# A change to a kernel

A Trainium2 kernel in raw Bass. Each change is traced through the code before it is run; then its result is given, and at the end why.

## The inputs

From the reference program:

~~~python
kernel_name = 'mk_conv_preact_d1_conv_nhwc256_5d8b51'
_drawn_inputs = setup_inputs
def setup_inputs(seed: int = 0):
    np.random.seed(seed)
    _w = jnp.asarray
    def _rec_inputs():
        import jax
        import jax.numpy as jnp
        _gk = jax.random.key(seed)
        x = -0.0003929 + 0.9999 * jax.random.normal(jax.random.fold_in(_gk, 1), (2, 128, 256, 256), jnp.float32)
        return x
    x = _rec_inputs()
    def _L0_conv_setup():
        import jax, jax.numpy as jnp
        import numpy as np
        NUM_HEADS = 4
        key = jax.random.key(seed)
        ks = jax.random.split(key, 5)
        B, T, F, C = (2, 128, 256, 256)
        s = 1.0 / np.sqrt(C)
        return {'x': jax.random.normal(ks[0], (B, T, F, C), jnp.float32), 'w_in': jax.random.normal(ks[1], (3 * C, C), jnp.float32) * s, 'b_in': jax.random.normal(ks[2], (3 * C,), jnp.float32) * 0.01, 'w_out': jax.random.normal(ks[3], (C, C), jnp.float32) * s, 'b_out': jax.random.normal(ks[4], (C,), jnp.float32) * 0.01, 'band': 16}
    _L0_conv_all = _L0_conv_setup()
    _L0_conv_in = {k: v for k, v in _L0_conv_all.items() if k in ('w_in', 'b_in', 'w_out', 'b_out', )}
    del _L0_conv_all
    return {
        "x": x,
        "L0_conv_w_in": _L0_conv_in["w_in"],
        "L0_conv_b_in": _L0_conv_in["b_in"],
        "L0_conv_w_out": _L0_conv_in["w_out"],
        "L0_conv_b_out": _L0_conv_in["b_out"],
    }
def setup_inputs(seed=0):
    import zlib
    import numpy as np
    out = dict(_drawn_inputs(seed))
    spreads = {}
    factors = {'L0_conv_b_in': 4.876, 'L0_conv_b_out': 6.043}
    for name, (base, spread) in spreads.items():
        noise = np.random.default_rng([zlib.crc32(name.encode()), seed]).standard_normal(out[name].shape)
        drawn = base * np.exp(spread * noise) if base else spread * noise
        out[name] = jnp.asarray(drawn.astype(out[name].dtype))
    for name, factor in factors.items():
        out[name] = (out[name] * factor).astype(out[name].dtype)
    return out
~~~

## The kernel

This version passes the check below.

~~~python
from contextlib import ExitStack
import numpy as np
import concourse.bass as bass
from concourse import mybir
from concourse.alu_op_type import AluOpType as ALU
F32 = mybir.dt.float32
F32R = mybir.dt.float32r
ACT = mybir.ActivationFunctionType
AX_X = mybir.AxisListType.X
P = 128
HEADS = 4
BAND = 16
GROUPS = 32
EPS = 1e-5
MASKED = -1e30
QB = 32
KB = 64
TOGETHER = 2
BODY = 2
STAT_RING = 4
CHUNK = 4
def block_order(ring):
    return [(q0, q0) for half in range(2) for q0 in range(QB * half, ring, KB)]
def constants(seq):
    ring = TOGETHER * seq
    mask = np.full((P, ring // QB, KB), MASKED, np.float32)
    for blk, (q0, k0) in enumerate(block_order(ring)):
        q = (q0 + np.arange(QB)) % ring
        k = (k0 - BAND + np.arange(KB)) % ring
        keep = (np.abs(q[:, None] - k[None, :]) <= BAND) & (q[:, None] // seq == k[None, :] // seq)
        mask[:, blk][np.tile(keep, (HEADS, 1))] = 0.0
    unit = np.eye(P, dtype=np.float32)
    size = 2 * P // GROUPS
    average = np.kron(np.eye(GROUPS, dtype=np.float32), np.full((size // 2, size // 2), 1.0 / size, np.float32))
    spread = np.kron(np.eye(GROUPS, dtype=np.float32), np.ones((1, size // 2), np.float32))
    return mask.reshape(P, -1), unit, average, spread
class Pair:
    def __init__(self, fixed, turn=None):
        self.fixed, self.turn = fixed, turn
    def __add__(self, n):
        return Pair(self.fixed + n, self.turn)
    def __sub__(self, n):
        return self + -n
    def over(self, n):
        if self.turn is None:
            return self.fixed // n
        return self.turn * (BODY // n) + self.fixed // n
    def slot(self, n):
        return self.fixed % n
    def counts(self, per_pair=1):
        return (self.over(1) + 1) * per_pair
def banded_attention(nc, x, w_in_t, w_out_t, b_in_c, b_out_r, mask_d, unit_d, average_d, spread_d, out):
    B, R, SEQ, C = x.shape
    D = C // HEADS
    KH = C // P
    RING = TOGETHER * SEQ
    TT = RING // P
    NB = RING // QB
    HB = NB // 2
    W3 = 3 * C
    ROWS = B * R
    PAIRS = ROWS // TOGETHER
    HALF = R // TOGETHER
    QSCALE = float(D) ** -0.5
    assert (B, HEADS * QB, KH, TT, D, KB, RING) == (2, P, 2, 4, 64, 2 * QB, 512) and 2 * BAND == QB
    HALO = BAND
    BLOCKS = block_order(RING)
    GS = C // GROUPS
    CT = CHUNK * SEQ // P
    CHUNKS = R // CHUNK
    HG = GROUPS // KH
    EARLY = 8
    LOOP0, LOOP0_END = EARLY, HALF - EARLY
    LOOP1, LOOP1_END = HALF, PAIRS - BODY
    SUMS = HALF - EARLY
    MEET, COLUMNS, SPREAD, SCALE = SUMS + 1, SUMS + 2, SUMS + 3, SUMS + 4
    assert CHUNKS == 2 * EARLY // BODY + (LOOP0_END - LOOP0) // BODY and CHUNK == TOGETHER * BODY
    assert EARLY % BODY == (LOOP1_END - LOOP1) % BODY == 0 and R % (CHUNK * STAT_RING) == 0 and SCALE + 1 < HALF
    x_blocks = x.rearrange("b r s c -> (b r s) c").rearrange("(m n i) (f j k) -> f i m n j k", n=NB, i=QB, k=KH, j=QB)
    x_pairs = x.rearrange("b (n r) (t p) c -> p (b n) (r t) c", p=P, r=TOGETHER)
    out_pairs = out.rearrange("b (n r) (t p) c -> p (b n) (r t) c", p=P, r=TOGETHER)
    flat = x.rearrange("b r s c -> (b r s) c")
    x_chunks = flat.rearrange("(n p j) c -> p n j c", p=P, j=CT)
    with ExitStack() as ctx:
        def sb(name, shape, dt=F32):
            return ctx.enter_context(nc.sbuf_tensor(name, shape, dt))
        def psum(name, shape):
            return ctx.enter_context(nc.psum_tensor(name, shape, F32))
        def sem(name):
            return ctx.enter_context(nc.semaphore(name))
        unit = sb("unit", [P, P])
        average = sb("average", [P, P])
        spread = sb("spread", [GROUPS, P])
        lanes_mean = sb("lanes_mean", [P, P])
        mask = sb("mask", [P, NB * KB])
        b_in = sb("b_in", [P, W3 // P])
        bq = sb("bq", [P, KH])
        b_out = sb("b_out", [P, C])
        w_in = sb("w_in", [P, KH, W3])
        w_out = sb("w_out", [P, KH, C])
        w_scaled = sb("w_scaled", [P, KH, W3])
        w_hi = [sb(f"w_hi{b}", [P, KH, W3], F32R) for b in range(B)]
        w_lo = [sb(f"w_lo{b}", [P, KH, W3], F32R) for b in range(B)]
        wo_hi = sb("wo_hi", [P, KH, C], F32R)
        wo_lo = sb("wo_lo", [P, KH, C], F32R)
        stat_x = sb("stat_x", [P, STAT_RING, CT, C])
        nat_dev = stat_x[:, 0, 0:2 * GROUPS * CHUNKS // C].rearrange("p j c -> p (j c)").rearrange(
            "p (g n e) -> p g n e", g=GROUPS, e=2)
        moments = sb("moments", [P, KH, R // 2, 6])
        nat_x = sb("nat_x", [P, KH, CT, P])
        nat_moments = sb("nat_moments", [P, GROUPS, CHUNKS, 2, 3])
        nat_sum = sb("nat_sum", [P, GROUPS])
        nat_mean = sb("nat_mean", [P, GROUPS])
        nat_square = sb("nat_square", [P, GROUPS])
        nat_cols = sb("nat_cols", [GROUPS, 2])
        stat = sb("stat", [P, KH, 2])
        neg_mean = [sb(f"neg_mean{b}", [P, 1]) for b in range(B)]
        rstd = sb("rstd", [P, 1])
        variance = sb("variance", [P, 1])
        newton = sb("newton", [P, 1])
        t1 = sb("t1", [P, KH])
        t2 = sb("t2", [P, KH])
        scrap = sb("scrap", [P, 1])
        xr = sb("xr", [P, 2, NB, QB, KH])
        x_turn = sb("x_turn", [P, KH, RING])
        res = sb("res", [P, 2, TT, C])
        xT = sb("xT", [P, 2, 2, KH, HALO + RING], F32R)
        q_sb = sb("q_sb", [P, KH, NB, QB])
        k_sb = sb("k_sb", [P, KH, RING])
        v_even = sb("v_even", [P, 2, TT, C])
        v_odd = sb("v_odd", [P, 2, TT, C])
        score = sb("score", [P, NB, KB])
        peak = sb("peak", [P, NB])
        prob = sb("prob", [P, NB * KB])
        probT = sb("probT", [P, 2, TT, HEADS, 2, QB])
        total = sb("total", [P, NB])
        oT = sb("oT", [P, 2, KH, RING], F32R)
        ring_bank = [psum(f"ring{i}", [P, RING]) for i in range(4)]
        ps_s = psum("ps_s", [P, 2, HB, KB])
        ps_o = psum("ps_o", [P, KH, RING])
        small = ps_s[:, 0].rearrange("p a b -> p (a b)")
        first_in = sem("first_in")
        w_in_here = sem("w_in_here")
        late_in = sem("late_in")
        stat_in = [sem(f"stat_in{i}") for i in range(STAT_RING)]
        stat_turned = sem("stat_turned")
        stat_taken = sem("stat_taken")
        nat_in = [sem(f"nat_in{i}") for i in range(KH)]
        nat_taken = sem("nat_taken")
        fin_dve = sem("fin_dve")
        fin_pe = sem("fin_pe")
        fin_act = sem("fin_act")
        table_back = sem("table_back")
        w_made = sem("w_made")
        zeros_set = sem("zeros_set")
        wo_high_made = sem("wo_high_made")
        wo_split = sem("wo_split")
        bq_made = sem("bq_made")
        pe_idle = sem("pe_idle")
        pool_idle = sem("pool_idle")
        x_in = [sem(f"x_in{i}") for i in range(2)]
        res_in = [sem(f"res_in{i}") for i in range(2)]
        x_turned = sem("x_turned")
        xhi_made = sem("xhi_made")
        xlo_made = sem("xlo_made")
        res_made = sem("res_made")
        qk_done = sem("qk_done")
        k_kept = sem("k_kept")
        q_kept = sem("q_kept")
        x_wrapped = sem("x_wrapped")
        v_done = sem("v_done")
        v_kept = sem("v_kept")
        v_moved = [sem(f"v_moved{i}") for i in range(2)]
        s_done = sem("s_done")
        s_masked = sem("s_masked")
        peak_found = sem("peak_found")
        s_shifted = sem("s_shifted")
        exp_done = sem("exp_done")
        total_made = sem("total_made")
        total_inverted = sem("total_inverted")
        p_made = sem("p_made")
        p_turned = sem("p_turned")
        p_kept = sem("p_kept")
        o_done = sem("o_done")
        ohi_made = sem("ohi_made")
        olo_made = sem("olo_made")
        y_done = sem("y_done")
        y_kept = sem("y_kept")
        y_out = [sem(f"y_out{i}") for i in range(2)]
        FIRST, LATE = 4, 3
        MEANS, VARIANCES, DEVIATIONS = (3, 24), (7, 25), (11, 29)
        SUMMED, CENTRED, COPIED = 16, 21, 23
        READ_MEAN, READ_COLUMNS, READ_CHANNELS = 17, 23, 25
        W_PARTS = [slice(0, C), slice(C, 2 * C), slice(2 * C, W3)]
        X_LOADS = P // QB
        Q_OPS = KH
        P_OPS = 4
        block = ctx.enter_context(nc.Block())
        def main(eng, step, loop0_end=LOOP0_END, loop1_end=LOOP1_END):
            for t in range(LOOP0):
                step(Pair(t), 0)
            with eng.Fori(0, (loop0_end - LOOP0) // BODY) as turn:
                for k in range(BODY):
                    step(Pair(LOOP0 + k, turn), 0)
            for t in range(loop0_end, HALF):
                step(Pair(t), 0)
            with eng.Fori(0, (loop1_end - LOOP1) // BODY) as turn:
                for k in range(BODY):
                    step(Pair(LOOP1 + k, turn), 1)
            for t in range(loop1_end, PAIRS):
                step(Pair(t), 1)
        def quarter(h, s):
            return h ^ s
        def at_step(t, n):
            return t.turn is None and t.fixed == n
        def stand_alone(eng, idle, pair):
            if pair.turn is not None:
                eng.sem_inc(idle, 1)
        def exists(pair):
            return pair.turn is not None or 0 <= pair.fixed < PAIRS
        def batch_of(pair, b):
            return pair.fixed // HALF if pair.turn is None else b
        def later(pair):
            return pair.turn is not None or pair.fixed >= 0
        def nat_units(t, b):
            if b == 1:
                return []
            if t.turn is None and t.fixed < EARLY:
                return [(t.fixed, 0), (t.fixed, 1)]
            if t.turn is not None or t.fixed < SUMS:
                return [(t.over(BODY) + EARLY // BODY, t.fixed % BODY)]
            return []
        @block.sync
        def _(sp):
            for dst, src in ((unit, unit_d), (average, average_d), (b_in, b_in_c), (spread, spread_d)):
                sp.dma_start(dst[:], src).then_inc(first_in, 16)
            def load_stat(place, turn_no, wait):
                if wait is not None:
                    sp.wait_ge(stat_turned, wait)
                sp.dma_start(stat_x[:, place:place + 1], x_chunks[:, bass.ds(turn_no, 1)]).then_inc(stat_in[place], 16)
            for n in range(STAT_RING):
                load_stat(n, n, None)
            with sp.Fori(0, CHUNKS // STAT_RING - 1) as turn:
                for n in range(STAT_RING):
                    load_stat(n, turn * STAT_RING + STAT_RING + n, turn * (4 * STAT_RING) + 4 * (n + 1))
            def load_x(pair):
                if later(pair - 2):
                    sp.wait_ge(x_turned, (pair - 2).counts())
                at = pair.slot(2)
                for f in range(P // QB):
                    sp.dma_start(xr[QB * f:QB * (f + 1), at:at + 1], x_blocks[f, :, bass.ds(pair.over(1), 1)]
                                 ).then_inc(x_in[at], 16)
            def load_res(pair):
                at = pair.slot(2)
                if later(pair - 2):
                    sp.wait_ge(y_out[at], pair.over(2) * 16)
                sp.dma_start(res[:, at:at + 1], x_pairs[:, bass.ds(pair.over(1), 1)]).then_inc(res_in[at], 16)
            def load_nat(chunk, k):
                sp.dma_start(nat_x[:, k:k + 1], x_chunks[:, bass.ds(chunk + CHUNKS, 1), :, P * k:P * (k + 1)]
                             ).then_inc(nat_in[k], 16)
            def next_nat(t, b):
                for chunk, k in nat_units(t, b):
                    if t.turn is not None or chunk + 1 < CHUNKS:
                        sp.wait_ge(nat_taken, chunk * KH + k + 1)
                        load_nat(chunk + 1, k)
            load_x(Pair(0))
            sp.dma_start(w_in[:], w_in_t.rearrange("(p k) n -> p k n", p=P)).then_inc(w_in_here, 16)
            for dst, src in ((mask[:], mask_d), (b_out[:], b_out_r),
                             (w_out[:], w_out_t.rearrange("(k p) n -> p k n", p=P))):
                sp.dma_start(dst, src).then_inc(late_in, 16)
            for n in range(1, 3):
                load_x(Pair(n))
            for k in range(KH):
                load_nat(0, k)
            def step(t, b):
                if exists(t + 3):
                    load_x(t + 3)
                load_res(t)
                if exists(t + 1):
                    move_v(t + 1)
                if later(t - 1):
                    store(t - 1)
                next_nat(t, b)
            def store(pair):
                sp.wait_ge(y_kept, pair.counts(2))
                at = pair.slot(2)
                sp.dma_start(out_pairs[:, bass.ds(pair.over(1), 1)], res[:, at:at + 1]).then_inc(y_out[at], 16)
            def move_v(pair):
                sp.wait_ge(v_kept, pair.counts(2))
                if later(pair - 2):
                    sp.wait_ge(o_done, (pair - 2).counts())
                h = pair.slot(2)
                sp.dma_start(v_odd[0:P - QB, h], v_even[QB:P, h]).then_inc(v_moved[h], 16)
                sp.dma_start(v_odd[P - QB:P, h, 0:TT - 1], v_even[0:QB, h, 1:TT]).then_inc(v_moved[h], 16)
                sp.dma_start(v_odd[P - QB:P, h, TT - 1], v_even[0:QB, h, 0]).then_inc(v_moved[h], 16)
            move_v(Pair(0))
            main(sp, step, LOOP0_END - BODY, LOOP1_END - BODY)
            store(Pair(PAIRS - 1))
            for at in range(2):
                sp.wait_ge(y_out[at], 16 * (PAIRS // 2))
        @block.tensor
        def _(pe):
            def mm(o, l, r, start=True, stop=True):
                return pe.matmul(o, l, r, start=start, stop=stop)
            pe.wait_ge(first_in, 16 * FIRST)
            def turn_chunk(n, before):
                for bank in range(4):
                    k, u = bank // 2, bank % 2
                    if before is not None:
                        pe.wait_ge(stat_taken, before - 4 + bank + 1)
                    for j in range(4):
                        last = pe.transpose(ring_bank[bank][:, P * j:P * (j + 1)],
                                            stat_x[:, n, 4 * u + j].rearrange("p (l k) -> p k l", k=KH)[:, k], unit[:])
                    last.then_inc(stat_turned, 1)
            for n in range(STAT_RING):
                pe.wait_ge(stat_in[n], 16)
                turn_chunk(n, 4 * n if n else None)
            with pe.Fori(0, CHUNKS // STAT_RING - 1) as turn:
                for n in range(STAT_RING):
                    pe.wait_ge(stat_in[n], turn * 16 + 32)
                    turn_chunk(n, turn * (4 * STAT_RING) + 4 * (STAT_RING + n))
            def average_groups():
                pe.wait_ge(fin_dve, 2)
                for k in range(KH):
                    last = mm(small[:, 0:2], average[:], stat[:, k], start=k == 0, stop=k == KH - 1)
                last.then_inc(fin_pe, 1)
                pe.wait_ge(fin_dve, 5)
                for k in range(KH):
                    last = mm(small[:, 8:9], average[:], t2[:, k:k + 1], start=k == 0, stop=k == KH - 1)
                last.then_inc(fin_pe, 1)
            def average_lanes(t):
                if at_step(t, MEET):
                    pe.wait_ge(s_masked, t.counts())
                    pe.wait_ge(fin_dve, SUMMED)
                    mm(small[:, 0:GROUPS], lanes_mean[:], nat_sum[:]).then_inc(fin_pe, 1)
                if at_step(t, COLUMNS):
                    pe.wait_ge(s_masked, t.counts())
                    pe.wait_ge(fin_dve, CENTRED)
                    mm(small[0:GROUPS, 0:1], nat_mean[:], lanes_mean[:, 0:1])
                    mm(small[0:GROUPS, 1:2], nat_square[:], lanes_mean[:, 0:1]).then_inc(fin_pe, 1)
                if at_step(t, SPREAD):
                    pe.wait_ge(s_masked, t.counts())
                    pe.wait_ge(fin_dve, COPIED)
                    mm(small[:, 8:10], spread[:], nat_cols[:]).then_inc(fin_pe, 1)
            def three(o, l_hi, l_lo, r_hi, r_lo, k):
                mm(o, l_hi, r_hi, start=k == 0, stop=False)
                mm(o, l_hi, r_lo, start=False, stop=False)
                return mm(o, l_lo, r_hi, start=False, stop=k == KH - 1)
            def weights_split(pair, b, n):
                if pair.turn is None and pair.fixed % HALF == 0:
                    pe.wait_ge(fin_dve, DEVIATIONS[b] + n)
            def project_q(pair, b):
                weights_split(pair, b, 1)
                pe.wait_ge(xlo_made, pair.counts())
                for m in range(KH):
                    if at_step(pair, 0):
                        pe.wait_ge(stat_taken, 4 * CHUNKS - 3 + m)
                    elif at_step(pair, 1):
                        pe.wait_ge(v_kept, m + 1)
                    elif at_step(pair, 2):
                        pe.wait_ge(v_kept, 2 + m + 1)
                    else:
                        pe.wait_ge(y_kept, (pair - 3).over(1) * 2 + m + 1)
                    turned_product(pair, b, ring_bank[m], m, slice(HALO, HALO + RING))
            def project_k(pair, b):
                weights_split(pair, b, 2)
                pe.wait_ge(x_wrapped, pair.counts())
                for m in range(KH):
                    if at_step(pair, 0):
                        pe.wait_ge(stat_taken, 4 * CHUNKS - 3 + 2 + m)
                    elif at_step(pair, 1):
                        pe.wait_ge(k_kept, m + 1)
                    else:
                        pe.wait_ge(p_kept, (pair - 2).over(1) * P_OPS + P_OPS // 2 * (m + 1))
                    turned_product(pair, b, ring_bank[2 + m], KH + m, slice(0, RING))
            def turned_product(pair, b, bank, m, tokens):
                h = pair.slot(2)
                cols = slice(P * m, P * (m + 1))
                for k in range(KH):
                    last = three(bank[:], w_hi[b][:, k, cols], w_lo[b][:, k, cols],
                                 xT[:, h, 0, k, tokens], xT[:, h, 1, k, tokens], k)
                last.then_inc(qk_done, 1)
            def project_v(pair, b):
                h = pair.slot(2)
                weights_split(pair, b, 3)
                for u in range(2):
                    pe.wait_ge(q_kept, pair.over(1) * KH + u + 1)
                    for n in range(2):
                        t = 2 * u + n
                        cols = slice(P * t, P * (t + 1))
                        for k in range(KH):
                            last = three(ring_bank[u][:, C * n:C * (n + 1)], xT[:, h, 0, k, cols], xT[:, h, 1, k, cols],
                                         w_hi[b][:, k, 2 * C:], w_lo[b][:, k, 2 * C:], k)
                    last.then_inc(v_done, 1)
            def window(ap, start, size):
                if start + size <= RING:
                    return ap[:, start:start + size]
                n = RING - start
                assert n * 2 == size
                return ap.rearrange("p (a b) -> p a b", b=n)[:, ::-(RING // n - 1)]
            def scores(pair):
                pe.wait_ge(q_kept, pair.counts(Q_OPS))
                pe.wait_ge(k_kept, pair.counts(KH))
                if later(pair - 1):
                    pe.wait_ge(s_masked, (pair - 1).counts())
                for n, count in ((MEET, READ_MEAN), (COLUMNS, READ_COLUMNS), (SPREAD, READ_CHANNELS)):
                    if at_step(pair, n + 1):
                        pe.wait_ge(fin_dve, count)
                stand_alone(pe, pe_idle, pair)
                for blk in [HB * (n % 2) + n // 2 for n in range(NB)]:
                    q0, k0 = BLOCKS[blk]
                    s, e = blk // HB, blk % HB
                    for h in range(HEADS):
                        lanes = slice(D * (h % 2), D * (h % 2 + 1))
                        at = QB * quarter(h, s)
                        last = mm(ps_s[at:at + QB, s, e], q_sb[lanes, h // 2, q0 // QB],
                                  window(k_sb[lanes, h // 2], k0, KB))
                last.then_inc(s_done, 1)
            def turn_p(pair):
                pe.wait_ge(p_made, pair.counts())
                for s in range(2):
                    if exists(pair + 1):
                        pe.wait_ge(k_kept, (pair + 1).over(1) * KH + s + 1)
                    else:
                        pe.wait_ge(p_kept, pair.over(1) * P_OPS)
                    for i in range(TT):
                        at = HB * KB * s + P * i
                        last = pe.transpose(ring_bank[2 + s][:, P * i:P * (i + 1)], prob[:, at:at + P], unit[:])
                    last.then_inc(p_turned, 1)
            def weigh_v(pair):
                half = pair.slot(2)
                pe.wait_ge(p_kept, pair.counts(P_OPS))
                pe.wait_ge(v_moved[half], (pair.over(2) + 1) * 48)
                if later(pair - 1):
                    pe.wait_ge(olo_made, (pair - 1).counts(KH))
                stand_alone(pe, pe_idle, pair)
                for s, v in enumerate((v_even, v_odd)):
                    for i in range(TT):
                        for h in range(HEADS):
                            o = ps_o[D * (h % 2):D * (h % 2 + 1), h // 2].rearrange(
                                "p (i c s q) -> p i c s q", c=2, s=2, q=QB)
                            last = mm(o[:, i, :, s],
                                      v[:, half, i, D * h:D * (h + 1)],
                                      probT[:, s, i, quarter(h, s)])
                last.then_inc(o_done, 1)
            def project_out(pair):
                if at_step(pair, 0):
                    pe.wait_ge(wo_split, KH)
                pe.wait_ge(olo_made, pair.counts(KH))
                for u in range(2):
                    if exists(pair + 2):
                        pe.wait_ge(v_kept, (pair + 2).over(1) * 2 + u + 1)
                    else:
                        pe.wait_ge(y_kept, (pair - 1).over(1) * 2 + u + 1)
                    for n in range(2):
                        t = 2 * u + n
                        cols = slice(P * t, P * (t + 1))
                        for k in range(KH):
                            last = three(ring_bank[u][:, C * n:C * (n + 1)], oT[:, 0, k, cols], oT[:, 1, k, cols],
                                         wo_hi[:, k], wo_lo[:, k], k)
                    last.then_inc(y_done, 1)
            average_groups()
            project_q(Pair(0), 0)
            project_k(Pair(0), 0)
            project_v(Pair(0), 0)
            def step(t, b):
                scores(t)
                if later(t - 1):
                    weigh_v(t - 1)
                if exists(t + 1):
                    project_q(t + 1, batch_of(t + 1, b))
                    project_k(t + 1, batch_of(t + 1, b))
                    project_v(t + 1, batch_of(t + 1, b))
                average_lanes(t)
                turn_p(t)
                if later(t - 1):
                    project_out(t - 1)
            main(pe, step)
            weigh_v(Pair(PAIRS - 1))
            project_out(Pair(PAIRS - 1))
        @block.scalar
        def _(act):
            def deviations(b):
                act.wait_ge(fin_dve, VARIANCES[b])
                act.activation(rstd[:], variance[:], ACT.Sqrt).then_inc(fin_act, 1)
            def bring_table():
                act.activation(scrap[:], b_in[:, 0:1], ACT.Exp).then_inc(table_back, 1)
            def split_w(b, n):
                act.wait_ge(w_made, 3 * b + n + 1)
                act.activation(w_hi[b][:, :, W_PARTS[n]], w_scaled[:, :, W_PARTS[n]], ACT.Identity).then_inc(fin_act, 1)
            def x_high(pair, b):
                if pair.turn is None and pair.fixed % HALF == 0:
                    act.wait_ge(fin_dve, MEANS[b])
                if later(pair - 2):
                    act.wait_ge(v_done, (pair - 2).counts(2))
                act.wait_ge(x_turned, pair.counts())
                act.activation(xT[:, pair.slot(2), 0, :, HALO:], x_turn[:], ACT.Identity,
                               bias=neg_mean[b][:, 0:1]).then_inc(xhi_made, 1)
            def keep_k(pair):
                if later(pair - 1):
                    act.wait_ge(s_done, (pair - 1).counts())
                for m in range(KH):
                    act.wait_ge(qk_done, pair.over(1) * 4 + KH + m + 1)
                    act.activation(k_sb[:, m], ring_bank[2 + m][:], ACT.Identity,
                                   bias=b_in[:, KH + m:KH + m + 1]).then_inc(k_kept, 1)
            def keep_q(pair):
                if later(pair - 1):
                    act.wait_ge(s_done, (pair - 1).counts())
                for m in range(KH):
                    act.wait_ge(qk_done, pair.over(1) * 4 + m + 1)
                    act.activation(q_sb[:, m], ring_bank[m][:].rearrange("p (a b) -> p a b", b=QB),
                                   ACT.Identity, bias=bq[:, m:m + 1], scale=QSCALE).then_inc(q_kept, 1)
            def keep_v(pair):
                half = pair.slot(2)
                if later(pair - 2):
                    act.wait_ge(o_done, (pair - 2).counts())
                    act.wait_ge(v_moved[half], pair.over(2) * 48)
                for u in range(2):
                    act.wait_ge(v_done, pair.over(1) * 2 + u + 1)
                    act.activation(v_even[:, half, 2 * u:2 * u + 2],
                                   ring_bank[u][:].rearrange("p (t c) -> p t c", c=C), ACT.Identity).then_inc(v_kept, 1)
            def exponent(pair):
                act.wait_ge(s_shifted, pair.counts())
                if later(pair - 1):
                    act.wait_ge(p_turned, (pair - 1).counts(2))
                act.activation(prob[:], score[:].rearrange("p a b -> p (a b)"), ACT.Exp).then_inc(exp_done, 1)
            def keep_p(pair):
                if later(pair - 1):
                    act.wait_ge(o_done, (pair - 1).counts())
                for s in range(2):
                    act.wait_ge(p_turned, pair.over(1) * 2 + s + 1)
                    for c in range(2):
                        lanes = slice(KB * c, KB * (c + 1))
                        act.activation(probT[lanes, s, :, :, c],
                                       ring_bank[2 + s][lanes].rearrange("p (i h q) -> p i h q", h=HEADS, q=QB),
                                       ACT.Identity).then_inc(p_kept, 1)
            def o_high(pair):
                act.wait_ge(o_done, pair.counts())
                if later(pair - 1):
                    act.wait_ge(y_done, (pair - 1).counts(2))
                for k in range(KH):
                    act.activation(oT[:, 0, k], ps_o[:, k], ACT.Identity,
                                   bias=b_in[:, 2 * KH + k:2 * KH + k + 1]).then_inc(ohi_made, 1)
            act.wait_ge(first_in, 16 * FIRST)
            act.wait_ge(zeros_set, 2)
            act.activation(bq[:], b_in[:, 0:KH], ACT.Identity, scale=QSCALE).then_inc(bq_made, 1)
            act.wait_ge(bq_made, 1)
            x_high(Pair(0), 0)
            deviations(0)
            split_w(0, 0)
            split_w(0, 1)
            split_w(0, 2)
            bring_table()
            keep_q(Pair(0))
            keep_k(Pair(0))
            act.wait_ge(late_in, 16 * LATE)
            for k in range(KH):
                act.activation(wo_hi[:, k], w_out[:, k], ACT.Identity).then_inc(wo_high_made, 1)
            keep_v(Pair(0))
            x_high(Pair(1), 0)
            def step(t, b):
                if later(t - 1):
                    o_high(t - 1)
                exponent(t)
                if exists(t + 1):
                    keep_q(t + 1)
                    keep_k(t + 1)
                    keep_v(t + 1)
                if at_step(t, SPREAD):
                    deviations(1)
                    bring_table()
                if exists(t + 2):
                    x_high(t + 2, batch_of(t + 2, b))
                keep_p(t)
                if at_step(t, SCALE):
                    for n in range(3):
                        split_w(1, n)
            main(act, step)
            o_high(Pair(PAIRS - 1))
        @block.gpsimd
        def _(pool):
            pool.memset(lanes_mean[:], 1.0 / P).then_inc(zeros_set, 1)
            pool.memset(probT[:], 0.0).then_inc(zeros_set, 1)
            pool.wait_ge(late_in, 16 * LATE)
            def residual(pair):
                at = pair.slot(2)
                pool.wait_ge(res_in[at], (pair.over(2) + 1) * 16)
                pool.wait_ge(p_made, pair.counts())
                pool.tensor_tensor(res[:, at], res[:, at], b_out[:].unsqueeze(1).broadcast_to([P, TT, C]),
                                   ALU.add).then_inc(res_made, 1)
            def wrap_x(pair):
                pool.wait_ge(xlo_made, pair.counts())
                stand_alone(pool, pool_idle, pair)
                h = pair.slot(2)
                pool.tensor_copy(xT[:, h, :, :, 0:HALO], xT[:, h, :, :, RING:RING + HALO]).then_inc(x_wrapped, 1)
            wrap_x(Pair(0))
            def step(t, b):
                if exists(t + 1):
                    wrap_x(t + 1)
                residual(t)
            main(pool, step)
        @block.vector
        def _(dve):
            def take_stats(bank, k, pair_no):
                return dve.bn_stats(moments[:, k, bass.ds(pair_no, 1)].rearrange("p a s -> p (a s)"), bank)
            def take_nats(t, b):
                for chunk, k in nat_units(t, b):
                    dve.wait_ge(nat_in[k], (chunk + 1) * 16)
                    for g in range(HG):
                        last = dve.bn_stats(nat_moments[:, HG * k + g, bass.ds(chunk, 1)]
                                            .rearrange("p a e s -> p (a e s)"), nat_x[:, k, :, GS * g:GS * (g + 1)])
                    last.then_inc(nat_taken, 1)
            def then(count, ins):
                ins.then_inc(fin_dve, 1)
                dve.wait_ge(fin_dve, count)
            def entries(tile):
                return tile.rearrange("p g n e -> p g (n e)")
            def gather(t):
                if at_step(t, SUMS):
                    dve.wait_ge(nat_taken, CHUNKS * KH)
                    dve.tensor_reduce(nat_square[:], entries(nat_moments[:, :, :, :, 2]), AX_X, ALU.add
                                      ).then_inc(fin_dve, 1)
                    dve.tensor_reduce(nat_sum[:], entries(nat_moments[:, :, :, :, 1]), AX_X, ALU.add
                                      ).then_inc(fin_dve, 1)
                if at_step(t, MEET):
                    dve.wait_ge(fin_pe, 3)
                    then(17, dve.tensor_scalar(nat_mean[:], small[:, 0:GROUPS], 0.5 / CHUNKS, None, ALU.mult))
                    wide = nat_mean[:].unsqueeze(2).broadcast_to([P, GROUPS, 2 * CHUNKS])
                    then(18, dve.tensor_tensor(entries(nat_dev), entries(nat_moments[:, :, :, :, 1]), wide,
                                               ALU.subtract))
                    then(19, dve.tensor_tensor(nat_dev, nat_dev, nat_dev, ALU.mult))
                    then(20, dve.tensor_reduce(nat_sum[:], entries(nat_dev), AX_X, ALU.add))
                    then(21, dve.scalar_tensor_tensor(out=nat_square[:], in0=nat_square[:], scalar=2.0 / (CT * GS),
                                                      in1=nat_sum[:], op0=ALU.mult, op1=ALU.add))
                if at_step(t, COLUMNS):
                    dve.wait_ge(fin_pe, 4)
                    then(22, dve.tensor_copy(nat_cols[:, 0:1], small[0:GROUPS, 0:1]))
                    then(23, dve.tensor_scalar(nat_cols[:, 1:2], small[0:GROUPS, 1:2], 0.5 / CHUNKS, None, ALU.mult))
                if at_step(t, SPREAD):
                    dve.wait_ge(fin_pe, 5)
                    then(24, dve.tensor_scalar(neg_mean[1][:], small[:, 8:9], -1.0, None, ALU.mult))
                    then(25, dve.tensor_scalar(variance[:], small[:, 9:10], EPS, None, ALU.add))
                    invert(1)
                if at_step(t, SCALE):
                    for n in range(3):
                        scale_w(1, n)
                if at_step(t, SCALE + 1):
                    for n in range(3):
                        low_w(1, n)
            def finish_turned():
                dve.wait_ge(stat_taken, 4 * CHUNKS)
                for k in range(KH):
                    then(1 + k, dve.bn_aggr(stat[:, k], moments[:, k].rearrange("p a s -> p (a s)")))
                dve.wait_ge(fin_pe, 1)
                then(3, dve.tensor_scalar(neg_mean[0][:], small[:, 0:1], -1.0, None, ALU.mult))
                then(4, dve.tensor_scalar(t1[:], stat[:, :, 0], neg_mean[0][:, 0:1], None, ALU.add))
                then(5, dve.tensor_tensor(t2[:], t1[:], t1[:], ALU.mult))
                dve.wait_ge(fin_pe, 2)
                then(6, dve.tensor_scalar(variance[:], small[:, 1:2], EPS, None, ALU.add))
                then(7, dve.tensor_tensor(variance[:], small[:, 8:9], variance[:], ALU.add))
            def invert(b):
                n = VARIANCES[b]
                dve.wait_ge(fin_act, 4 * b + 1)
                then(n + 1, dve.reciprocal(rstd[:], rstd[:]))
                then(n + 2, dve.scalar_tensor_tensor(out=newton[:], in0=rstd[:], scalar=-0.5, in1=rstd[:],
                                                     op0=ALU.mult, op1=ALU.mult))
                then(n + 3, dve.tensor_tensor(newton[:], newton[:], variance[:], ALU.mult))
                then(n + 4, dve.scalar_tensor_tensor(out=rstd[:], in0=newton[:], scalar=1.5, in1=rstd[:],
                                                     op0=ALU.add, op1=ALU.mult))
            def scale_w(b, n):
                dve.tensor_scalar(w_scaled[:, :, W_PARTS[n]], w_in[:, :, W_PARTS[n]],
                                  rstd[:, 0:1], None, ALU.mult).then_inc(w_made, 1)
            def low_w(b, n):
                dve.wait_ge(fin_act, 4 * b + n + 2)
                part = W_PARTS[n]
                dve.tensor_tensor(w_lo[b][:, :, part], w_scaled[:, :, part], w_hi[b][:, :, part].bitcast(F32),
                                  ALU.subtract).then_inc(fin_dve, 1)
            def x_low(pair, b):
                dve.wait_ge(xhi_made, pair.counts())
                dve.scalar_tensor_tensor(out=xT[:, pair.slot(2), 1, :, HALO:], in0=x_turn[:],
                                         scalar=neg_mean[b][:, 0:1],
                                         in1=xT[:, pair.slot(2), 0, :, HALO:].bitcast(F32),
                                         op0=ALU.add, op1=ALU.subtract).then_inc(xlo_made, 1)
            def turn_x(pair):
                dve.wait_ge(x_in[pair.slot(2)], (pair.over(2) + 1) * X_LOADS * 16)
                if later(pair - 1):
                    dve.wait_ge(xlo_made, (pair - 1).counts())
                dve.transpose(x_turn[:].rearrange("p k (n i) -> p k n i", i=QB),
                              xr[:, pair.slot(2)].rearrange("p n j k -> p k n j")).then_inc(x_turned, 1)
            def mask_scores(pair):
                dve.wait_ge(s_done, pair.counts())
                if later(pair - 1):
                    dve.wait_ge(exp_done, (pair - 1).counts())
                dve.tensor_tensor(score[:], ps_s[:].rearrange("p s a b -> p (s a) b"),
                                  mask[:].rearrange("p (a b) -> p a b", b=KB), ALU.add).then_inc(s_masked, 1)
            def find_peaks(pair):
                dve.wait_ge(s_masked, pair.counts())
                dve.tensor_reduce(peak[:], score[:], AX_X, ALU.max).then_inc(peak_found, 1)
            def shift_scores(pair):
                dve.wait_ge(peak_found, pair.counts())
                dve.tensor_tensor(score[:], score[:], peak[:].unsqueeze(2).broadcast_to([P, NB, KB]),
                                  ALU.subtract).then_inc(s_shifted, 1)
            def o_low(pair):
                for k in range(KH):
                    dve.wait_ge(ohi_made, pair.over(1) * KH + k + 1)
                    dve.scalar_tensor_tensor(out=oT[:, 1, k], in0=ps_o[:, k],
                                             scalar=b_in[:, 2 * KH + k:2 * KH + k + 1],
                                             in1=oT[:, 0, k].bitcast(F32),
                                             op0=ALU.add, op1=ALU.subtract).then_inc(olo_made, 1)
            def keep_y(pair):
                dve.wait_ge(res_made, pair.counts())
                at = pair.slot(2)
                for u in range(2):
                    dve.wait_ge(y_done, pair.over(1) * 2 + u + 1)
                    y = res[:, at, 2 * u:2 * u + 2].rearrange("p t c -> p (t c)")
                    dve.tensor_tensor(y, ring_bank[u][:], y, ALU.add).then_inc(y_kept, 1)
            def sum_exps(pair):
                dve.wait_ge(exp_done, pair.counts())
                dve.tensor_reduce(total[:], prob[:].rearrange("p (a b) -> p a b", b=KB), AX_X,
                                  ALU.add).then_inc(total_made, 1)
                dve.wait_ge(total_made, pair.counts())
                dve.reciprocal(total[:], total[:]).then_inc(total_inverted, 1)
            def divide_exps(pair):
                dve.wait_ge(total_inverted, pair.counts())
                p = prob[:].rearrange("p (a b) -> p a b", b=KB)
                dve.tensor_tensor(p, p, total[:].unsqueeze(2).broadcast_to([P, NB, KB]),
                                  ALU.mult).then_inc(p_made, 1)
            with dve.Fori(0, CHUNKS // STAT_RING) as turn:
                for n in range(STAT_RING):
                    for bank in range(4):
                        k, u = bank // 2, bank % 2
                        dve.wait_ge(stat_turned, turn * (4 * STAT_RING) + 4 * n + bank + 1)
                        take_stats(ring_bank[bank][:], k, turn * (2 * STAT_RING) + 2 * n + u).then_inc(stat_taken, 1)
            finish_turned()
            turn_x(Pair(0))
            x_low(Pair(0), 0)
            invert(0)
            dve.wait_ge(w_in_here, 16)
            scale_w(0, 0)
            scale_w(0, 1)
            low_w(0, 0)
            scale_w(0, 2)
            low_w(0, 1)
            low_w(0, 2)
            dve.wait_ge(late_in, 16 * LATE)
            for k in range(KH):
                dve.wait_ge(wo_high_made, k + 1)
                dve.tensor_tensor(wo_lo[:, k], w_out[:, k], wo_hi[:, k].bitcast(F32),
                                  ALU.subtract).then_inc(wo_split, 1)
            turn_x(Pair(1))
            x_low(Pair(1), 0)
            def step(t, b):
                mask_scores(t)
                find_peaks(t)
                shift_scores(t)
                if later(t - 1):
                    o_low(t - 1)
                sum_exps(t)
                divide_exps(t)
                if exists(t + 2):
                    turn_x(t + 2)
                take_nats(t, b)
                gather(t)
                if exists(t + 2):
                    x_low(t + 2, batch_of(t + 2, b))
                if later(t - 1):
                    keep_y(t - 1)
            main(dve, step)
            o_low(Pair(PAIRS - 1))
            keep_y(Pair(PAIRS - 1))
def kernel(**inputs):
    import concourse.bacc as bacc
    from concourse.bass_utils import run_bass_kernel_spmd
    x = np.ascontiguousarray(inputs["x"])
    b_in, b_out = np.asarray(inputs["L0_conv_b_in"]), np.asarray(inputs["L0_conv_b_out"])
    mask, unit, average, spread = constants(x.shape[2])
    arrays = {
        "x": x,
        "w_in_t": np.ascontiguousarray(np.asarray(inputs["L0_conv_w_in"]).T),
        "w_out_t": np.ascontiguousarray(np.asarray(inputs["L0_conv_w_out"]).T),
        "b_in_c": np.ascontiguousarray(b_in.reshape(-1, P).T),
        "b_out_r": np.ascontiguousarray(np.broadcast_to(b_out, (P, b_out.size))),
        "mask": mask, "unit": unit, "average": average, "spread": spread,
    }
    nc = bacc.Bacc("TRN2", target_bir_lowering=False, num_devices=1)
    args = [nc.dram_tensor(f"in_{n}", a.shape, mybir.dt.from_np(a.dtype), kind="ExternalInput").ap()
            for n, a in arrays.items()]
    out = nc.dram_tensor("out", x.shape, F32, kind="ExternalOutput").ap()
    banded_attention(nc, *args, out)
    r = run_bass_kernel_spmd(nc, [{f"in_{n}": a for n, a in arrays.items()}], core_ids=[0])
    return r.results[0]["out"]
~~~

## The check

Each version is built for the chip and then run in the instruction-level simulator with its race detector on. The run must end, and the outputs must be finite and agree with the reference within bounds. A version can fail by a data race, a semaphore race, a deadlock, NaN or inf, wrong values, a read of memory that it has not written, or a refusal by the build. The simulator fills memory that was never written with NaN and refuses most reads of bytes that still belong to an earlier tile.

## Change 1, to the kernel above

~~~diff
--- before.py
+++ after.py
@@ -132,12 +132,12 @@
         score = sb("score", [P, NB, KB])
         peak = sb("peak", [P, NB])
         prob = sb("prob", [P, NB * KB])
-        probT = sb("probT", [P, 2, TT, HEADS, 2, QB])
+        probT = sb("probT", [P, 2, TT, HEADS, QB])
         total = sb("total", [P, NB])
         oT = sb("oT", [P, 2, KH, RING], F32R)
         ring_bank = [psum(f"ring{i}", [P, RING]) for i in range(4)]
         ps_s = psum("ps_s", [P, 2, HB, KB])
-        ps_o = psum("ps_o", [P, KH, RING])
+        ps_o = psum("ps_o", [P, 2, KH, RING // 2])
         small = ps_s[:, 0].rearrange("p a b -> p (a b)")
         first_in = sem("first_in")
         w_in_here = sem("w_in_here")
@@ -156,6 +156,8 @@
         wo_high_made = sem("wo_high_made")
         wo_split = sem("wo_split")
         bq_made = sem("bq_made")
+        bias_carried = sem("bias_carried")
+        bias_added = sem("bias_added")
         pe_idle = sem("pe_idle")
         pool_idle = sem("pool_idle")
         x_in = [sem(f"x_in{i}") for i in range(2)]
@@ -194,7 +196,7 @@
         W_PARTS = [slice(0, C), slice(C, 2 * C), slice(2 * C, W3)]
         X_LOADS = P // QB
         Q_OPS = KH
-        P_OPS = 4
+        P_OPS = 2
         block = ctx.enter_context(nc.Block())
         def main(eng, step, loop0_end=LOOP0_END, loop1_end=LOOP1_END):
             for t in range(LOOP0):
@@ -211,6 +213,10 @@
                 step(Pair(t), 1)
         def quarter(h, s):
             return h ^ s
+        def by_halves(row):
+            return row.rearrange("p (i c q) -> p i c q", c=2, q=KB)
+        def tiles_first(halves):
+            return halves.rearrange("p c (i q) -> p i c q", q=KB)
         def at_step(t, n):
             return t.turn is None and t.fixed == n
         def stand_alone(eng, idle, pair):
@@ -328,6 +334,13 @@
                 for k in range(KH):
                     last = mm(small[:, 8:9], average[:], t2[:, k:k + 1], start=k == 0, stop=k == KH - 1)
                 last.then_inc(fin_pe, 1)
+            def carry_bias():
+                pe.wait_ge(late_in, 16 * LATE)
+                for k in range(KH):
+                    last = mm(ps_o[:, 0].rearrange("p k t -> p (k t)")[:, 0:C],
+                              b_in[:, 2 * KH + k:2 * KH + k + 1].broadcast_to([P, P]), w_out[:, k],
+                              start=k == 0, stop=k == KH - 1)
+                last.then_inc(bias_carried, 1)
             def average_lanes(t):
                 if at_step(t, MEET):
                     pe.wait_ge(s_masked, t.counts())
@@ -431,17 +444,18 @@
                 half = pair.slot(2)
                 pe.wait_ge(p_kept, pair.counts(P_OPS))
                 pe.wait_ge(v_moved[half], (pair.over(2) + 1) * 48)
+                if at_step(pair, 0):
+                    pe.wait_ge(bias_added, 1)
                 if later(pair - 1):
                     pe.wait_ge(olo_made, (pair - 1).counts(KH))
                 stand_alone(pe, pe_idle, pair)
                 for s, v in enumerate((v_even, v_odd)):
                     for i in range(TT):
-                        for h in range(HEADS):
-                            o = ps_o[D * (h % 2):D * (h % 2 + 1), h // 2].rearrange(
-                                "p (i c s q) -> p i c s q", c=2, s=2, q=QB)
-                            last = mm(o[:, i, :, s],
-                                      v[:, half, i, D * h:D * (h + 1)],
-                                      probT[:, s, i, quarter(h, s)])
+                        for h, c in [(2 * k + e ^ c, c) for k in range(KH) for e in range(2) for c in range(2)]:
+                            keys = slice(KB * c, KB * (c + 1))
+                            at = KB * i + QB * s
+                            last = mm(ps_o[D * (h % 2):D * (h % 2 + 1), c, h // 2, at:at + QB],
+                                      v[keys, half, i, D * h:D * (h + 1)], probT[keys, s, i, quarter(h, s)])
                 last.then_inc(o_done, 1)
             def project_out(pair):
                 if at_step(pair, 0):
@@ -460,6 +474,7 @@
                                          wo_hi[:, k], wo_lo[:, k], k)
                     last.then_inc(y_done, 1)
             average_groups()
+            carry_bias()
             project_q(Pair(0), 0)
             project_k(Pair(0), 0)
             project_v(Pair(0), 0)
@@ -529,20 +544,17 @@
                     act.wait_ge(o_done, (pair - 1).counts())
                 for s in range(2):
                     act.wait_ge(p_turned, pair.over(1) * 2 + s + 1)
-                    for c in range(2):
-                        lanes = slice(KB * c, KB * (c + 1))
-                        act.activation(probT[lanes, s, :, :, c],
-                                       ring_bank[2 + s][lanes].rearrange("p (i h q) -> p i h q", h=HEADS, q=QB),
-                                       ACT.Identity).then_inc(p_kept, 1)
+                    act.activation(probT[:, s], ring_bank[2 + s][:].rearrange("p (i h q) -> p i h q", h=HEADS, q=QB),
+                                   ACT.Identity).then_inc(p_kept, 1)
             def o_high(pair):
                 act.wait_ge(o_done, pair.counts())
                 if later(pair - 1):
                     act.wait_ge(y_done, (pair - 1).counts(2))
                 for k in range(KH):
-                    act.activation(oT[:, 0, k], ps_o[:, k], ACT.Identity,
-                                   bias=b_in[:, 2 * KH + k:2 * KH + k + 1]).then_inc(ohi_made, 1)
+                    act.activation(by_halves(oT[:, 0, k]), tiles_first(ps_o[:, :, k]), ACT.Identity
+                                   ).then_inc(ohi_made, 1)
             act.wait_ge(first_in, 16 * FIRST)
-            act.wait_ge(zeros_set, 2)
+            act.wait_ge(zeros_set, 1)
             act.activation(bq[:], b_in[:, 0:KH], ACT.Identity, scale=QSCALE).then_inc(bq_made, 1)
             act.wait_ge(bq_made, 1)
             x_high(Pair(0), 0)
@@ -580,8 +592,7 @@
         @block.gpsimd
         def _(pool):
             pool.memset(lanes_mean[:], 1.0 / P).then_inc(zeros_set, 1)
-            pool.memset(probT[:], 0.0).then_inc(zeros_set, 1)
-            pool.wait_ge(late_in, 16 * LATE)
+            pool.wait_ge(bias_added, 1)
             def residual(pair):
                 at = pair.slot(2)
                 pool.wait_ge(res_in[at], (pair.over(2) + 1) * 16)
@@ -703,10 +714,8 @@
             def o_low(pair):
                 for k in range(KH):
                     dve.wait_ge(ohi_made, pair.over(1) * KH + k + 1)
-                    dve.scalar_tensor_tensor(out=oT[:, 1, k], in0=ps_o[:, k],
-                                             scalar=b_in[:, 2 * KH + k:2 * KH + k + 1],
-                                             in1=oT[:, 0, k].bitcast(F32),
-                                             op0=ALU.add, op1=ALU.subtract).then_inc(olo_made, 1)
+                    dve.tensor_tensor(by_halves(oT[:, 1, k]), tiles_first(ps_o[:, :, k]),
+                                      by_halves(oT[:, 0, k]).bitcast(F32), ALU.subtract).then_inc(olo_made, 1)
             def keep_y(pair):
                 dve.wait_ge(res_made, pair.counts())
                 at = pair.slot(2)
@@ -743,6 +752,9 @@
             low_w(0, 1)
             low_w(0, 2)
             dve.wait_ge(late_in, 16 * LATE)
+            dve.wait_ge(bias_carried, 1)
+            dve.tensor_tensor(b_out[:], ps_o[:, 0].rearrange("p k t -> p (k t)")[:, 0:C], b_out[:],
+                              ALU.add).then_inc(bias_added, 1)
             for k in range(KH):
                 dve.wait_ge(wo_high_made, k + 1)
                 dve.tensor_tensor(wo_lo[:, k], w_out[:, k], wo_hi[:, k].bitcast(F32),
~~~

### Trace

1. The hunks, in order.
- `probT` loses its `c` axis: [P, 2, TT, HEADS, QB].
- `ps_o` becomes [P, 2, KH, RING // 2], still 4096 B per partition, two banks, now indexed by `c` first.
- Semaphores `bias_carried` and `bias_added` are new.
- `P_OPS` goes from 4 to 2.
- Helpers `by_halves` and `tiles_first` are new.
- TensorE gains `carry_bias`, writing `ps_o` bank 0 from `b_in` and `w_out`.
- `weigh_v` contracts over 64 keys and waits for `bias_added` at pair 0.
- ScalarE: `keep_p` makes one copy per `s`, `o_high` drops the bias and reads `ps_o[:, :, k]`, and the wait on `zeros_set` falls to 1.
- Pool: the `probT` memset is gone, and the wait changes from `late_in` to `bias_added`.
- VectorE: `o_low` becomes a `tensor_tensor` over `ps_o[:, :, k]`, and an add into `b_out` is new.

2. Does dropping the zero blocks keep the product? A transposed tile i holds 128 key columns, which are blocks e=2i and 2i+1. Block c lies on partitions 64c..64c+63, with columns quarter*32+q. The copy writes `probT[:, s]` as (i h q) = 4*4*32 = 512, the whole bank. The matmul takes `probT[keys, s, i, quarter(h, s)]`, [64, 32], and `v[keys, half, i, D*h:...]`, [64, 64]. Each block meets only its own keys, as the zeros arranged before. Every byte of `probT` is written before it is read, so the memset is not missed.

3. Do the loops cover every (h, c)? `2 * k + e ^ c` parses as (2k+e)^c. For k=0 the list is (0,0), (1,1), (1,0), (0,1). For k=1 it is (2,0), (3,1), (3,0), (2,1). All eight appear. The output start `at = 64i + 32s` runs 0, 64, 128, 192 for s=0 and 32 to 224 for s=1, so with 32 columns the 256 columns fill exactly. Each matmul has start=True, and nothing accumulates across them, so cleared bits do no harm.

4. Do row tiles meet in a bank? Keys 0-63 are row tile 0 and write `ps_o[..., 0, ...]`. Keys 64-127 are row tile 64 and write `ps_o[..., 1, ...]`. A c plane is 2*256*4 = 2048 B, one bank. Row tile and bank therefore go together, and two row tiles never share a bank. Output partitions start at 0 or 64, which is legal.

5. Does the readout restore token order? The old column was 128i + 64c + 32s + q. `tiles_first` gives [p, i=4, c=2, q=64] from c planes with column 64i+q. `by_halves` splits 512 as (i c q) with the same sizes. The shapes match and the order is the old one. There are three free dims, within the 3-D patterns of `tensor_tensor`, with one PSUM input and one SBUF input. The F32R tile is bitcast to F32 for reading as before.

6. Is the bias algebra right? The rows of `prob` sum to one after division, so a v bias adds b_v to o, and b_v times w_out to y. `carry_bias` sums over p and k of b_in[p, 4+k] * w_out[p, k, c]. `b_in` column 4+k holds channel 512+128k+p, and `w_out` row (k p) is channel 128k+p, so they agree. A stride-0 stationary operand repeats the sum on all 128 output rows, and `b_out` is replicated over partitions too. Values should agree.

7. Are the new accesses ordered? PE waits for `first_in` at the top and `late_in` at 48 before `carry_bias`. VectorE waits for `late_in` and `bias_carried`, then adds into `b_out`. Pool reads `b_out` only after `bias_added`. `weigh_v(Pair(0))` waits for `bias_added` before overwriting bank 0. `carry_bias` waits on nothing VectorE does later, and the late loads on SP precede the first waits on steps. No cycle closes.

8. Counts with P_OPS=2. For pair 2, `project_k` waits for `p_kept` 0*2+1 and then 2, meaning the copies of s=0 and s=1 of pair 0: banks 2 and 3, correct. For pair 100 it waits for 197 and 198, again pair 98's. `weigh_v` waits for 2*(pair+1). The last `turn_p` (pair 127) waits for 254, which is all of pair 126. `zeros_set` now receives a single increment, and its only wait is 1.

9. Who reads `ps_o`, and when? The old code read `ps_o[:, k]`, which was bank k alone. Now ScalarE reads `ps_o[:, :, k]`, which is half of bank 0 and half of bank 1, for k=0 and again for k=1. VectorE's `o_low` waits only for `ohi_made` at pair*2+k+1. For pair 0, ScalarE finishes k=0, raising `ohi_made` to 1, and goes directly to its k=1 read of banks 0 and 1. VectorE's wait at 1 then passes and it reads k=0 from banks 0 and 1. Is there a wait between ScalarE k=1 and VectorE k=0? `o_high` has waits only before its loop, for `o_done` and `y_done` of earlier work. So nothing orders them.

10. Are these the same quadrants? Both instructions span all 128 partitions, so all four quadrants of both banks are shared, at disjoint columns. The Trainium skill's page "PSUM — Partial Sum Buffer" says that ScalarE and VectorE touching one bank and quadrant at once collide, reads against reads and disjoint columns included. Before the change, ScalarE's k=1 was in bank 1 while VectorE's k=0 was in bank 0, which kept them apart. Every pair from 0 to 127 meets this whenever VectorE reaches `o_low` as ScalarE moves on. Whether the race detector counts two reads as a conflict is not decided by the printed lines.

11. Are later writes safe? `weigh_v(pair)` waits for `olo_made` at pair*2. The second `o_low` follows `ohi_made` for k=1, so both readers are done. `oT` is reused after `y_done` of the previous pair, as before.

12. Weighing. Layout, values, counts, new semaphores and row tiles all close. What remains is the unordered ScalarE and VectorE access to the same two banks, opened by moving `c` outermost in `ps_o` while the handoff `ohi_made` stays per k. No other fault competes with it. The forecast is a PSUM bank conflict, with real doubt because both accesses are reads at disjoint columns; a detector that needs a write would let this version pass.

Verdict before the run: it fails with a data race (chance of passing: 50 in 100).

### Result

The version failed with a data race.

~~~text
PsumBankConflict: PSUM bank conflict (core 0): DVE READ(ps_o) and the earlier Activation READ(ps_o) both use PSUM bank 6, partitions 0-31, and nothing orders them: the earlier instruction is Activation instruction #28 and engine DVE is only synchronized with Activation instructions through #27.
Prior Instruction I-6125 : ACT Activation out=[dt.float32r@oT_set+512:[[2048, 128], [1, 512]]] in=[dt.float32@ps_o_set+256:[[1024, 128], [64, 4], [512, 2], [1, 64]], 0, 1, 0] func=ActivationFunctionType.Identity  update:S[ohi_made]++1
Current Instruction I-7357 : DVE TensorTensor wait:S[ohi_made]>=1 out=[dt.float32r@oT_set+1024:[[2048, 128], [1, 512]]] in=[dt.float32@ps_o_set:[[1024, 128], [64, 4], [512, 2], [1, 64]], dt.float32@oT_set:[[2048, 128], [1, 512]]] op=AluOpType.subtract  update:S[olo_made]++1
~~~

## Trying a fix

Step 9 found this fault. `ohi_made`>=1 covers Activation only through #27; its #28 is the k=1 read at `ps_o`+256, while DVE reads k=0, both in bank 6. `o_low` must wait for both `o_high` reads; the layout by `c` can stay.

~~~diff
--- before.py
+++ after.py
@@ -713,6 +713,6 @@
                                   ALU.subtract).then_inc(s_shifted, 1)
             def o_low(pair):
+                dve.wait_ge(ohi_made, pair.counts(KH))
                 for k in range(KH):
-                    dve.wait_ge(ohi_made, pair.over(1) * KH + k + 1)
                     dve.tensor_tensor(by_halves(oT[:, 1, k]), tiles_first(ps_o[:, :, k]),
                                       by_halves(oT[:, 0, k]).bitcast(F32), ALU.subtract).then_inc(olo_made, 1)
~~~

For pair 0 the wait becomes 2, so both ScalarE reads of banks 6 and 7 finish before either VectorE read. `o_high` waits for nothing between its two increments, so no cycle forms. The next pair's increments follow `o_done`, which follows `olo_made`, so the count stays exact. The remaining risk is a value or ordering fault after pair 0 that the first stop hid; the trace's counts make that unlikely. Chance of passing: 88 in 100.

The patched version passed the check.

The pass confirms that with `o_low` waiting for both increments of `ohi_made` no conflict is left in the simulator, and that no later fault was hidden; the patched version was not run on a chip. The patch cures the fault and keeps the whole change. It gives up the overlap of VectorE's first subtract with ScalarE's second copy. A handoff per `c` plane in `o_high` and `o_low` could keep an overlap.

## Why change 1 failed

The rule is the PSUM page's, and the message enforces it: two engines may not use one bank and quadrant at once, reads and disjoint columns included. In the passing kernel `ps_o[:, k]` was one bank, so a handoff per `k` also kept the engines in different banks. On a chip overlapping reads raise `PSUM_COLLISION` and mostly return wrong data; this kernel's overlap there was not run.

The trace in hindsight. Steps 9 and 10 decided it, and both hold. Recounted and right: the eight (h, c) pairs, the 2048-byte plane, the waits 197, 198 and 254, and `olo_made` at pair*2. The result settles the doubt of steps 10 and 12: the checker does count two reads at disjoint columns as a conflict. The PSUM page quoted in step 10 already gave that rule for the chip, so an even chance was too cautious. The bias algebra and the new semaphores, closed in steps 6 and 7, stand unchanged in the patched version, which passed.

To carry over. When a PSUM tile's axes are reordered, recompute which banks and quadrants each slice covers for every engine. Then check, for any two engines, that a per-slice handoff either keeps their overlapping accesses in different banks or quadrants or orders them, even if both only read.
